# A change to a kernel

A Trainium2 kernel in raw Bass. Each change is traced through the code before it is run; then its result is given, and at the end why.

## The inputs

The reference program's inputs, by name, type and shape:

~~~text
x: float32 [8, 512, 256]
ctx_1024: float32 [8, 1024, 256]
mask_BxSxS2_bk1: bool [8, 512, 1024]
L0_xattn_Wq: float32 [256, 256]
L0_xattn_bq: float32 [256]
L0_xattn_Wk: float32 [256, 256]
L0_xattn_bk: float32 [256]
L0_xattn_Wv: float32 [256, 256]
L0_xattn_bv: float32 [256]
L0_xattn_Wo: float32 [256, 256]
L0_xattn_bo: float32 [256]
L0_ffn_Ws1: float32 [256, 1024]
L0_ffn_bs1: float32 [1024]
L0_ffn_Ws2: float32 [512, 256]
L0_ffn_bs2: float32 [256]
L0_ffn_We1: float32 [12, 256, 1536]
L0_ffn_be1: float32 [12, 1536]
L0_ffn_We2: float32 [12, 768, 256]
L0_ffn_be2: float32 [12, 256]
L0_ffn_Wr: float32 [256, 12]
L0_ffn_br: float32 [12]
~~~

## The kernel

This version passes the check below. Parts that the changes do not touch are left out, as marked.

~~~python
# ... lines 1 to 6 stand in the diff
P = 128
B, TQ, TK, D = 8, 512, 1024, 256
H, DH = 16, 16
LEFT = 2
QT = TQ // P
DT = D // P
N = B * TQ
NT = N // P
KC = 256
NPAIR = H // 2
PARTS = 4
GROUPS = H // 4
E, HS, HR = 12, 512, 768
TAU = 1.5
# ... lines 21 to 27 stand in the diff
    LEFT_OVER = ("scattered", "rows_out", "ratio", "meta_link", "meta")
    ONLY_MASKED = ("mask_loaded", "mask_ready", "negm", "odd_last", "xn2_saved")
    def __init__(self, nc, ctx, name, chunks, buffers, masked, before=None):
        self.name, self.chunks, self.buffers, self.masked = name, chunks, buffers, masked
        c = len(chunks)
        self.nc_ = c
        self.per = dict(
# ... lines 35 to 37 left out
            qstk_w=32, qs_loaded=128, kstk_w=32 * c, kz_loaded=(96 if masked else 128) * c,
            s_mm=32 * c, max_done=32 * c, negm=1, mT_mm=1, mT_ready=1, m_saved=16, m_rows=32,
            st_mm=32 * c, exp_done=32 * c, pv_mm=8 * c, oT_ready=4, oX_mm=4, rec=4, on_ready=4,
            onT_mm=2, onT_set=2, o_mm=2, res_ready=1, x1_done=2, ln2_link=2, ve2=1, rstd2=1,
# ... lines 42 to 52 stand in the diff
                                                                B - LEFT if n in self.LEFT_OVER else B)
                          for n in self.per}
    def start_ahead(self, eng):
        for n, s in self.sem.items():
            if self.ahead[n]:
                eng.sem_inc(s, self.ahead[n])
    def until(self, eng, name, count, alone=False):
        if isinstance(count, int) and count <= 0:
            return
        eng.wait_ge(self.sem[name], count + self.ahead[name])
        if alone and not isinstance(count, int):
            eng.sem_inc(self.passed, 1)
    def of(self, name, b, k):
        return b * self.per[name] + k
BANKS = 3
# ... lines 68 to 74 stand in the diff
    def sb(name, shape, dt):
        return ctx.enter_context(nc.sbuf_tensor(f"{path.name}_{name}", shape, dt))
# ... lines 77 to 85 left out
    cbuf = sb("cbuf", [P, 2, D], FP32)
# ... lines 87 to 90 left out
    NV = C if general else 2
    Qs = [sb(f"Qs{u}", [P, NPAIR, TQ], FP16) for u in range(NB)]
    Kz = [sb(f"Kz{u}", [P, NPAIR, 2, KC], FP16) for u in range(nk)]
    V = [sb(f"V{u}", [P, 2, H, 32], FP32) for u in range(NV)]
    NPT = 4 if general else 8
    PT = sb("PT", [P, NPT, TQ], FP32)
    mx = sb("mx", [P, QT, H, C], FP32)
    negm = sb("negm", [P, 2, QT, H], FP32)
# ... lines 99 to 117 left out
    if not general:
        WORDS, LASTW = TK // 4, KC // 4
# ... lines 120 to 124 left out
        worst = sb("worst", [P, WORDS], I32)
        most = sb("most", [P, 1], FP32)
        odd_row = sb("odd_row", [P, 1], FP32)
    if general:
        xn2 = sb("xn2", [P, QT, DX], FP32)
        mask8 = sb("mask8", [P, QT, TK], U8)
        maskb = sb("maskb", [P, QT, TK], BF16)
    psS = [ctx.enter_context(nc.psum_tensor(f"{path.name}_psS{i}", [P, 512], FP32)) for i in range(2)]
    psT = [ctx.enter_context(nc.psum_tensor(f"{path.name}_psT{i}", [P, 512], FP32)) for i in range(2)]
    psV = ctx.enter_context(nc.psum_tensor(f"{path.name}_psV", [P, 512], FP32))
    psM = [ctx.enter_context(nc.psum_tensor(f"{path.name}_psM{i}", [P, 512], FP32)) for i in range(BANKS)]
    qstk, kstk = scratch["qstk"], scratch["kstk"]
    x_v = io["x"].rearrange("b (t p) d -> b p t d", p=P)
    c_v = io["ctx"].rearrange("b (c t p) d -> b c p t d", p=P, t=2)
# ... lines 139 to 146 left out
    def xn2_of(b):
        return xn2 if general else keep["xn2"][:, b * QT:(b + 1) * QT, :]
    def two(b):
        return 0 if general else b % 2
    def real(b):
# ... lines 152 to 157 stand in the diff
    def _(sp):
        def until_sp(name, count):
            until(sp, name, count, alone=True)
        def load_x(b):
            until_sp("xn_ready", of("xn_ready", b, 0))
            sp.dma_start(xbuf[:], x_v[b]).then_inc(sem["x_loaded"], 16)
        def load_ctx(b, i):
            until_sp("cT_mm", of("cT_mm", b, i))
            sp.dma_start(cbuf[:], c_v[b, path.chunks[i]]).then_inc(sem["ctx_loaded"], 16)
# ... lines 167 to 170 left out
        def write_q(b):
            until_sp("qs_loaded", of("qs_loaded", b, 0))
            for part, (tile, done) in enumerate(((qh, "qh"), (ql, "ql"))):
                until_sp(done, of(done, b, DT))
                sp.dma_start(qstk[part].rearrange("(o p) q -> p o q", p=P), tile[:]).then_inc(sem["qstk_w"], 16)
        def stack_q(b):
            until_sp("qstk_w", of("qstk_w", b, 32))
            until_sp("st_mm", of("st_mm", b - NB + 1, 0))
            for j in range(2):
                for s, part in enumerate((0, 1, 0)):
                    r = 64 * j + DH * s
                    src = qstk[part].rearrange("(t j r) q -> j r t q", j=2, r=DH)
                    sp.dma_start(qs(b)[r:r + DH, :, :], src[j]).then_inc(sem["qs_loaded"], 16)
                r = 64 * j + 48
                sp.dma_start(qs(b)[r:r + 1, :, :], scratch["zero_row"][:, 0:NPAIR, :]).then_inc(sem["qs_loaded"], 16)
        def write_k(b, i):
            n = sem_per["kz_loaded"] // C
            until_sp("kz_loaded", of("kz_loaded", b, n * i))
            for part, (tile, done) in enumerate(((kh, "kh"), (kl, "kl"))):
                until_sp(done, of(done, b, i + 1))
                sp.dma_start(kstk[part].rearrange("(o p) k -> p o k", p=P), tile[:]).then_inc(sem["kstk_w"], 16)
        def stack_k(b, i):
            until_sp("kstk_w", of("kstk_w", b, 32 * (i + 1)))
            until_sp("st_mm", of("st_mm", b - NB + 1, 0))
            for j in range(2):
                for s, part in enumerate((0, 0, 1)):
                    r = 64 * j + DH * s
                    src = kstk[part].rearrange("(t j r) k -> j r t k", j=2, r=DH)
                    sp.dma_start(kz(b, i)[r:r + DH, :, j, :], src[j]).then_inc(sem["kz_loaded"], 16)
                if not general:
                    r = 64 * j + 49
                    row = scratch["kmask"][b:b + 1, path.chunks[i] * KC:(path.chunks[i] + 1) * KC]
                    sp.dma_start(kz(b, i)[r:r + MASK_ROWS, :, j, :],
                                 row.unsqueeze(1).to_broadcast([MASK_ROWS, NPAIR, KC])).then_inc(sem["kz_loaded"], 16)
        def extra_rows():
            until_sp("cleared", 1)
            for j in range(2):
                r = 64 * j + 48
                for tile in Qs:
                    sp.dma_start(tile[r:r + DH, :, :], scratch["q_rows"].unsqueeze(1).to_broadcast([DH, NPAIR, TQ]))\
                        .then_inc(sem["extras"], 16)
                for tile in Kz:
                    sp.dma_start(tile[r:r + DH, :, j, :],
                                 scratch["k_rows"].unsqueeze(1).to_broadcast([DH, NPAIR, KC])).then_inc(sem["extras"], 16)
# ... lines 215 to 223 left out
        def save_xn2(b):
            until_sp("xn2_ready", of("xn2_ready", b, 1))
            sp.dma_start(keep["xn2"][:, bass.ds(b * QT, QT), 0:D], xn2[:, :, 0:D]).then_inc(sem["xn2_saved"], 16)
        def load_words(b):
            until_sp("odd_link", of("odd_link", b, 0))
            sp.dma_start(words[:].bitcast(U8), m_v[b]).then_inc(sem["words_loaded"], 16)
            sp.dma_start(shown[:].bitcast(U8), io["mask"][b, 0, TK - KC:TK].partition_broadcast(P))\
                .then_inc(sem["words_loaded"], 16)
        if general:
            extra_rows()
            until_sp("extras", sem_per["extras"])
# ... lines 235 to 250 left out
        def slot(b):
# ... lines 252 to 259 left out
            if real(b + 3):
                load_ctx(b + 3, 0)
            if real(b + 2):
                stack_q(b + 2)
            if b >= 0 and real(b + 1):
                load_words(b + 1)
# ... lines 266 to 279 stand in the diff
        down = dict(b=0, n=0, end=0)
        across = dict(b=0, n=0, end=0, share=0, turn=0)
# ... lines 282 to 303 left out
        def transposes(what, b, src, done, reader, these=range(DT)):
# ... lines 305 to 307 left out
                    mm = nc.tensor.transpose(ps[:, t * P:(t + 1) * P], src[:, t, dt * P:(dt + 1) * P], keep["ident"][:])
# ... lines 309 to 316 left out
        def x_T(b, dt):
            until(pe, "xn_ready", of("xn_ready", b, 1))
            transposes("xT", b, xn, "xT_mm", "xT_set", [dt])
        def c_T(b, i):
            until(pe, "ctx_loaded", of("ctx_loaded", b, 16 * (i + 1)))
            ps = misc("cT", b, "cT_set", i + 1)
            for dt in range(DT):
                for t in range(2):
                    mm = nc.tensor.transpose(ps[:, dt * KC + t * P:dt * KC + (t + 1) * P],
                                             cbuf[:, t, dt * P:(dt + 1) * P], keep["ident"][:])
            mm.then_inc(sem["cT_mm"], 1)
        def q_proj(b, o):
            until(pe, "xT_set", of("xT_set", b, 2))
            ps = misc(f"Q{o}", b, "ql", o + 1)
            nc.tensor.matmul(ps[:], keep["Wq"][:, 0, o * P:(o + 1) * P], xT[:, 0, :], start=True, stop=False)
            step()
            nc.tensor.matmul(ps[:], keep["Wq"][:, 1, o * P:(o + 1) * P], xT[:, 1, :], start=False, stop=True)\
                .then_inc(sem["q_mm"], 1)
        def k_proj(b, i):
            until(pe, "cT_set", of("cT_set", b, i + 1))
            ps = misc("K", b, "kl", i + 1)
            for o in range(DT):
                if o:
                    step()
                mm = product(ps[:, o * KC:(o + 1) * KC], w_cols("Wk", o * P, P), lambda dt: cT[:, dt, :])
            mm.then_inc(sem["k_mm"], 1)
        def v_proj(b, i):
            ps = misc("V", b, "v_ready", i + 1)
            for t in range(2):
                if t:
                    step()
                mm = product(ps[:, t * D:(t + 1) * D], lambda dt: cT[:, dt, t * P:(t + 1) * P], w_cols("Wv", 0, D))
            mm.then_inc(sem["v_mm"], 1)
        def scores(b, n):
# ... lines 351 to 355 left out
            if general:
                for j in range(2):
                    mm = nc.tensor.matmul(out[:, j * KC:(j + 1) * KC], keep["negI"][:],
                                          maskb[:, t, c * KC:(c + 1) * KC], start=False, stop=(j == 1))
            mm.then_inc(sem["s_mm"], 1)
# ... lines 361 to 369 stand in the diff
                until(pe, "max_done", of("max_done", b, 32))
            else:
                until(pe, "negm", of("negm", b, 1))
            ps = misc("mT", b, "mT_ready")
            for t in range(QT):
                mm = nc.tensor.transpose(ps[0:H, t * P:(t + 1) * P], negm[:, two(b), t, :], keep["ident"][:])
# ... lines 376 to 406 left out
                mm = nc.tensor.transpose(ps[:, t * P:(t + 1) * P], oT[:, g % 2, t * P:(t + 1) * P], keep["ident"][:])
# ... lines 408 to 467 left out
        def slot(b):
# ... lines 469 to 482 left out
                    one_score_T()
                    one_score()
# ... lines 485 to 490 stand in the diff
            step()
# ... lines 492 to 510 stand in the diff
                x2_T(b - 2)
            weigh(b - 1, 7)
# ... lines 513 to 522 left out
            step()
            if real(b - 1):
# ... lines 525 to 540 stand in the diff
            if real(b - 1):
                on_T(b - 1)
# ... lines 543 to 560 left out
            rest()
            if b == B:
# ... lines 563 to 569 stand in the diff
        def copy_T(what, dst, b, dt, done):
            nc.scalar.activation(dst[:, dt, :], psM[MISC[f"{what}{dt}"]][:], ACT.Copy).then_inc(sem[done], 1)
        def set_xT(b, dt):
            until(act, "q_mm", of("q_mm", b, 0))
            until(act, "xT_mm", of("xT_mm", b, dt + 1))
            copy_T("xT", xT, b, dt, "xT_set")
        def set_cT(b, i):
            until(act, "v_mm", of("v_mm", b, i))
            until(act, "cT_mm", of("cT_mm", b, i + 1))
            nc.scalar.activation(cT[:].rearrange("p a k -> p (a k)"), psM[MISC["cT"]][:], ACT.Copy).then_inc(sem["cT_set"], 1)
        def q_high(b, o):
            until(act, "qstk_w", of("qstk_w", b, 0))
            until(act, "q_mm", of("q_mm", b, o + 1))
            nc.scalar.activation(qh[:, o, :], psM[MISC[f"Q{o}"]][:], ACT.Identity, bias=keep["bqk"][:, o:o + 1])\
                .then_inc(sem["qh"], 1)
        def k_high(b, i):
            until(act, "kstk_w", of("kstk_w", b, 32 * i))
            until(act, "k_mm", of("k_mm", b, i + 1))
            for o in range(DT):
                ins = nc.scalar.activation(kh[:, o, :], psM[MISC["K"]][:, o * KC:(o + 1) * KC], ACT.Identity,
                                           bias=keep["bqk"][:, 2 + o:3 + o])
            ins.then_inc(sem["kh"], 1)
        def max_T(b):
            until(act, "m_rows", of("m_rows", b, 0))
            until(act, "mT_mm", of("mT_mm", b, 1))
            nc.scalar.activation(mT16[:], psM[MISC["mT"]][0:H, :], ACT.Copy).then_inc(sem["mT_ready"], 1)
        def exps(b, k, these=range(4)):
            for i in these:
# ... lines 598 to 601 left out
                nc.scalar.activation(PT[:, n % NPT, :], psT[n % 2][:], ACT.Exp).then_inc(sem["exp_done"], 1)
        def out_T(b, g):
            until(act, "oX_mm", of("oX_mm", b, g - 1))
            until(act, "pv_mm", of("pv_mm", b, 2 * C * (g + 1)))
            nc.scalar.activation(oT[:, g % 2, :], psV[:], ACT.Copy).then_inc(sem["oT_ready"], 1)
# ... lines 607 to 640 left out
        def slot(b):
# ... lines 642 to 644 left out
                        exps(batch, n // 4, [n % 4])
            exp(b - 1, 23, 24)
# ... lines 647 to 667 stand in the diff
                set_x2T(b - 2, 0)
            exp(b, 1)
# ... lines 670 to 672 left out
                out_T(b - 1, 3)
            exp(b, 2, 3, 4, 5, 6, 7, 8)
# ... lines 675 to 684 stand in the diff
            exp(b, 13)
            if real(b - 1):
                set_onT(b - 1, 1)
            exp(b, 14, 15, 16)
# ... lines 689 to 695 stand in the diff
        ahead = dict(b=None, n=0, left=0)
        def one_maximum():
            if ahead["left"]:
                maximum(ahead["b"], ahead["n"])
                ahead.update(n=ahead["n"] + 1, left=ahead["left"] - 1)
        def moments(b, src, st, mom, link):
            for t in range(QT):
                ins = nc.vector.bn_stats(st[:, t, :], src[:, t, :])
            ins.then_inc(sem[link], 1)
            until(dve, link, of(link, b, 1), alone=True)
            for t in range(QT):
                ins = nc.vector.bn_aggr(mom[:, t, :], st[:, t, :])
            ins.then_inc(sem[link], 1)
        def normalise(src, mom, rs, dst):
            for t in range(QT):
                ins = nc.vector.tensor_scalar(dst[:, t, 0:D], src[:, t, :], mom[:, t, 0:1], rs[:, t:t + 1],
                                              ALU.subtract, ALU.mult)
            return ins
        def ln1_moments(b):
            until(dve, "x_loaded", of("x_loaded", b, 16), alone=True)
            moments(b, xbuf, stats, mv, "ln1_link")
        def ln1(b):
            until(dve, "rstd1", of("rstd1", b, 1))
            until(dve, "xT_mm", of("xT_mm", b, 0))
            normalise(xbuf, mv, rstd, xn).then_inc(sem["xn_ready"], 1)
        def q_low(b, o):
            until(dve, "qstk_w", of("qstk_w", b, 0))
            until(dve, "qh", of("qh", b, o + 1))
            nc.vector.scalar_tensor_tensor(ql[:, o, :], psM[MISC[f"Q{o}"]][:], keep["bqk"][:, o:o + 1], qh[:, o, :],
                                           ALU.add, ALU.subtract).then_inc(sem["ql"], 1)
        def k_low(b, i):
            until(dve, "kstk_w", of("kstk_w", b, 32 * i))
            until(dve, "kh", of("kh", b, i + 1))
            for o in range(DT):
                ins = nc.vector.scalar_tensor_tensor(kl[:, o, :], psM[MISC["K"]][:, o * KC:(o + 1) * KC],
                                                     keep["bqk"][:, 2 + o:3 + o], kh[:, o, :], ALU.add, ALU.subtract)
            ins.then_inc(sem["kl"], 1)
        def v_bias(b, i):
            until(dve, "pv_mm", of("pv_mm", b - (0 if general else NV - 1), 0))
            until(dve, "v_mm", of("v_mm", b, i + 1))
            for t in range(2):
                ins = nc.vector.tensor_tensor(vs(b, i)[:, t, :, 0:DH],
                                              psM[MISC["V"]][:, t * D:(t + 1) * D].rearrange("p (h r) -> p h r", h=H),
                                              keep["bv"][:].rearrange("p (h r) -> p h r", h=H), ALU.add)
            ins.then_inc(sem["v_ready"], 1)
# ... lines 741 to 755 left out
                                        AX.X, ALU.max, negate=True).then_inc(sem["negm"], 1)
# ... lines 757 to 787 left out
                                    keep["br"][:].unsqueeze(1).to_broadcast([P, QT, E]), ALU.add).then_inc(sem["rt_link"], 1)
        def route(b, beside=None):
# ... lines 790 to 809 left out
            ins.then_inc(sem["rt_link"], 1)
# ... lines 811 to 814 left out
        def places(b):
# ... lines 816 to 823 left out
            for k in range(2):
                ins = nc.vector.tensor_tensor(picked[:, k, :, :], place[:], keep["pick"][:, k, bass.ds(b * QT, QT), :], ALU.mult)
            ins.then_inc(sem["place_link"], 1)
# ... lines 827 to 837 left out
        def odd_keys(b):
# ... lines 839 to 844 left out
            nc.vector.tensor_tensor(diff[:, WORDS - LASTW:], sums[:, WORDS - LASTW:], shown4[:], ALU.bitwise_xor)\
                .then_inc(sem["odd_link"], 1)
# ... lines 847 to 854 stand in the diff
                until(dve, "st_mm", of("st_mm", b, 0))
                nc.vector.tensor_copy(maskb[:], mask8[:]).then_inc(sem["mask_ready"], 1)
                ln1_moments(b)
                ln1(b)
# ... lines 859 to 877 left out
        def slot(b):
            def begin(k):
                if real(b + 1):
                    ahead.update(b=b + 1, n=sum(SCORES[:k]), left=SCORES[k])
# ... lines 882 to 889 stand in the diff
            begin(0)
# ... lines 891 to 901 left out
            if real(b - 2):
# ... lines 903 to 915 stand in the diff
            if real(b - 1):
# ... lines 917 to 927 left out
            if real(b - 2):
# ... lines 929 to 939 stand in the diff
            if real(b):
# ... lines 941 to 949 left out
            if b == B - 1:
# ... lines 951 to 959 stand in the diff
        def rstd_of(b, mom, link, rs, done, half):
            until(pool, link, of(link, b, 2))
# ... lines 962 to 964 left out
            nc.gpsimd.tensor_tensor(rs[:], rs[:], keep["minus_half"][:], ALU.pow).then_inc(sem[done], 1)
        def res_bias(b):
            until(pool, "res_loaded", of("res_loaded", b, 16))
            for t in range(QT):
                ins = nc.gpsimd.tensor_tensor(xres[:, t, :], xres[:, t, :], keep["bo"][:], ALU.add)
            ins.then_inc(sem["res_ready"], 1)
        def keep_x1(b):
            until(pool, "x1_done", of("x1_done", b, 2))
            for t in range(QT):
                ins = nc.gpsimd.tensor_tensor(keep["acc"][:, bass.ds(b * QT + t, 1), :].rearrange("p o d -> p (o d)"),
                                              xres[:, t, :], keep["bs2"][:], ALU.add)
            ins.then_inc(sem["acc_done"], 1)
        def scatter(b):
            until(pool, "place_link", of("place_link", b, 5), alone=True)
            for t in range(QT):
                for k in range(2):
                    pool.indirect_dma_start(out=scratch["xs"][:, :],
                                            out_offset=bass.IndirectOffsetOnAxis(ap=pos[two(b)][:, k, t:t + 1], axis=0),
                                            in_=xn2_of(b)[:, t, :], in_offset=None, bounds_check=X_ROWS - 1)\
                        .then_inc(sem["scattered"], 16)
        def meta(b):
            rows = xn2_of(b)
# ... lines 987 to 989 left out
            nc.gpsimd.tensor_copy(rows[:, :, D + 3], keep["tok"][:, now])
            nc.gpsimd.tensor_scalar(mix[0][:], ratios[:], 1.0, None, ALU.add).then_inc(sem["meta_link"], 1)
            until(pool, "meta_link", of("meta_link", b, 1), alone=True)
            nc.gpsimd.tensor_tensor(mix[1][:], mix[0][:], keep["minus_one"][:, 0:QT], ALU.pow).then_inc(sem["meta_link"], 1)
            until(pool, "meta_link", of("meta_link", b, 2))
            nc.gpsimd.tensor_tensor(mix[2][:], ratios[:], mix[1][:], ALU.mult).then_inc(sem["meta"], 1)
            until(pool, "meta", of("meta", b, 1), alone=True)
            nc.gpsimd.tensor_copy(rows[:, :, D + 1], mix[2][:])
            nc.gpsimd.tensor_tensor(rows[:, :, D + 2], mix[1][:], mix[2][:], ALU.subtract).then_inc(sem["meta"], 1)
# ... lines 999 to 1008 left out
        def rstd1(b):
# ... lines 1010 to 1028 stand in the diff
                rstd2_(b)
                keep_x1(b)
# ... lines 1031 to 1034 left out
        def slot(b):
# ... lines 1036 to 1045 left out
            if real(b - 4) and not left_over(b - 4):
                rows_out(b - 4)
# ... lines 1048 to 1150 stand in the diff
    keep = {}
    for w, n in (("Wq", D), ("Wk", D), ("Wv", D), ("Wo", D), ("Wr", E)):
        keep[w] = sb(w, [P, DT, n], FP32)
    keep["bqk"] = sb("bqk", [P, 4], FP32)
    for v, n in (("bv", D), ("bo", D), ("bs2", D), ("br", E)):
        keep[v] = sb(v, [P, n], FP32)
    keep["ident"] = sb("ident", [P, P], FP32)
    keep["negI"] = sb("negI", [P, P], BF16)
    keep["ones16"] = sb("ones16", [P, P], FP16)
    keep["ones32"] = sb("ones32", [P, 1], FP32)
    keep["below"] = sb("below", [P, P], FP16)
    keep["region"] = sb("region", [P, E], FP32)
    keep["next_row"] = sb("next_row", [P, E], FP32)
    keep["row"] = sb("row", [P, 2, NT], FP32)
    keep["iota_i"] = sb("iota_i", [P, E], I32)
    keep["iota_e"] = sb("iota_e", [P, E], FP32)
    keep["minus_half"] = sb("minus_half", [P, QT], FP32)
    keep["acc"] = sb("acc", [P, NT, D], FP32)
    keep["xn2"] = sb("xn2", [P, NT, DX], FP32)
    keep["topf"] = sb("topf", [P, NT, 2], FP32)
    keep["tok"] = sb("tok", [P, NT], I32)
    keep["minus_one"] = sb("minus_one", [P, LEFT * QT], FP32)
# ... lines 1173 to 1176 left out
def scratch_tensors(nc):
    def dram(name, shape, dt):
        return nc.dram_tensor(name, shape, dt).ap()
    return dict(qstk=dram("qstk", [2, D, TQ], FP16), kstk=dram("kstk", [2, D, KC], FP16),
                xs=dram("expert_in", [X_ROWS, DX], FP32),
                max_rows=dram("max_rows", [H, TQ], FP16), kmask=dram("kmask_rows", [B, TK], FP16), q_rows=dram("q_rows", [DH, TQ], FP16),
                k_rows=dram("k_rows", [DH, KC], FP16), zero_row=dram("zero_row", [1, NPAIR, TQ], FP16))
NB = 256
NBT = NB // P
NBLK = (2 * N + E * (NB - 1)) // NB
REGION = N + NB
X_ROWS = E * REGION + NB
# ... lines 1189 to 1199 left out
        self.per = dict(x_loaded=16, xT_mm=1, xh=1, xl=1, h_mm=pairs, gelu=pairs, act=pairs, acth=pairs,
                        actl=pairs, y_mm=1, y_ready=1, meta_loaded=16, w_link=1, w_set=1, t_link=2, t_set=1, y_scaled=1, added=16 * NBT, row_done=1)
        self.ahead = dict(self.per, added=0)
        self.passed = ctx.enter_context(nc.semaphore(f"{name}_passed"))
        self.sem = {n: ctx.enter_context(nc.semaphore(f"{name}_{n}")) for n in self.per}
    start_ahead, until, of = Path.start_ahead, Path.until, Path.of
# ... lines 1206 to 1209 left out
def feed_forward(nc, io, keep, scratch, shared, expert):
    ctx = ExitStack()
    def sb(name, shape, dt):
        return ctx.enter_context(nc.sbuf_tensor(f"ff_{name}", shape, dt))
    def semaphore(name):
        return ctx.enter_context(nc.semaphore(f"ff_{name}"))
# ... lines 1216 to 1282 left out
    link, cleared, zeroed = semaphore("link"), semaphore("cleared"), semaphore("zeroed")
    scattered, last_ready = semaphore("scattered"), semaphore("last_ready")
# ... lines 1285 to 1291 left out
    stored = semaphore("stored")
# ... lines 1293 to 1295 left out
    def of(stage, name, m, k=0):
# ... lines 1297 to 1299 left out
    def experts(eng, before, body, piece=None):
# ... lines 1301 to 1339 left out
    block = ctx.enter_context(nc.Block())
# ... lines 1341 to 1344 left out
        def until(stage, name, count):
            stage.until(sp, name, count, alone=True)
        def load_shared(m):
            until(shared, "xT_mm", of(shared, "xT_mm", m))
            sp.dma_start(xrow[shared][:], keep["xn2"][:, bass.ds(m * NBT, NBT), 0:D]).then_inc(shared.sem["x_loaded"], 16)
# ... lines 1350 to 1405 left out
        nc.gpsimd.tensor_copy(last[:, :, D + 3], keep["tok"][:, now])
        nc.gpsimd.tensor_scalar(mix[0][:], ratio[:], 1.0, None, ALU.add).then_inc(meta_link, 1)
        pool.wait_ge(meta_link, 1)
        nc.gpsimd.tensor_tensor(mix[1][:], mix[0][:], keep["minus_one"][:], ALU.pow).then_inc(meta_link, 1)
# ... lines 1410 to 1459 left out
            mm = nc.tensor.transpose(psB[:, 72 * i:72 * i + n], b_raw[0:n, i, :], keep["ident"][0:n, 0:n])
# ... lines 1461 to 1501 left out
                mm = nc.tensor.matmul(psB[:, 256 + t * E:256 + (t + 1) * E], keep["below" if s == t else "ones16"][:],
                                      chosen[:, s, :], start=(s == 0), stop=(s == t))
# ... lines 1504 to 1508 left out
                mm = nc.tensor.matmul(psB[:, 320 + e * NBT + j:321 + e * NBT + j], passed_by[:, q, e, :], keep["ones16"][:, 0:1],
                                      start=(t == 0), stop=(q == len(LISTS) - 1 or LISTS[q + 1][0] > j))
# ... lines 1511 to 1522 left out
        for hi, lo, src in shared_parts:
# ... lines 1524 to 1534 left out
        def ffn(stage, m, gate_bias, more, beside=None):
# ... lines 1536 to 1587 left out
    def _(dve):
# ... lines 1589 to 1594 left out
        for i, (hi, lo, src) in enumerate(shared_parts):
# ... lines 1596 to 1616 left out
            nc.vector.tensor_copy(tokf[:], keep["tok"][:, 0:SEEN])
# ... lines 1618 to 1644 left out
        def ffn(stage, m, bias, more, result, beside=None):
# ... lines 1646 to 1693 left out
        def row_weights(n, j):
# ... lines 1695 to 1698 left out
            if j == 4:
                expert.until(dve, "w_link", of(expert, "w_link", n, 1), alone=True)
                expert.until(dve, "y_scaled", of(expert, "y_scaled", n), alone=True)
                nc.vector.tensor_tensor(wrow[:], eq[:], rowmeta[:, :, 1], ALU.add).then_inc(expert.sem["w_set"], 1)
# ... lines 1703 to 1708 left out
        def expert_rows(e):
            def rows(n):
                expert.until(dve, "y_scaled", of(expert, "y_scaled", n))
                for i in range(NBT):
                    ins = nc.vector.tensor_tensor(ysb[:, i, :], psY[i][:, 0:D], b2[:, bass.ds(e, 1), :].rearrange("p o d -> p (o d)"), ALU.add)
# ... lines 1714 to 1716 left out
            nc.vector.tensor_copy(e_now[:], keep["iota_e"][:, bass.ds(e, 1)])
# ... lines 1718 to 1723 left out
def xattn_moe(nc, io):
    ctx = ExitStack()
    with ctx:
        keep, scratch = keep_tensors(nc, ctx), scratch_tensors(nc)
# ... lines 1728 to 1735 stand in the diff
        feed_forward(nc, io, keep, scratch, shared, expert)
_INS = dict(x="x", ctx="ctx_1024", mask="mask_BxSxS2_bk1", Wq="L0_xattn_Wq", bq="L0_xattn_bq", Wk="L0_xattn_Wk",
            bk="L0_xattn_bk", Wv="L0_xattn_Wv", bv="L0_xattn_bv", Wo="L0_xattn_Wo", bo="L0_xattn_bo",
            Ws1="L0_ffn_Ws1", bs1="L0_ffn_bs1", Ws2="L0_ffn_Ws2", bs2="L0_ffn_bs2", We1="L0_ffn_We1",
            be1="L0_ffn_be1", We2="L0_ffn_We2", be2="L0_ffn_be2", Wr="L0_ffn_Wr", br="L0_ffn_br")
def kernel(**inputs):
# ... lines 1742 to 1746 left out
    arrays, io = {}, {}
    for short, name in _INS.items():
        a = _np.ascontiguousarray(inputs[name])
        arrays[f"in_{name}_dram"] = a
        io[short] = nc.dram_tensor(f"in_{name}_dram", a.shape, _mybir.dt.from_np(a.dtype), kind="ExternalInput").ap()
    io["out"] = nc.dram_tensor("out_0_dram", (B, TQ, D), FP32, kind="ExternalOutput").ap()
# ... lines 1753 to 1755 left out
~~~

## The check

Each version is built for the chip and then run in the instruction-level simulator with its race detector on. The run must end, and the outputs must be finite and agree with the reference within bounds. A version can fail by a data race, a semaphore race, a deadlock, NaN or inf, wrong values, a read of memory that it has not written, or a refusal by the build. The simulator fills memory that was never written with NaN and refuses most reads of bytes that still belong to an earlier tile.

## Change 1, to the kernel above

~~~diff
--- before.py
+++ after.py
@@ -1,6 +1,7 @@
 import concourse.bass as bass
 from concourse import mybir
 from contextlib import ExitStack
+import struct
 FP32, FP16, BF16 = mybir.dt.float32, mybir.dt.float16, mybir.dt.bfloat16
 I32, U32, U8 = mybir.dt.int32, mybir.dt.uint32, mybir.dt.uint8
 ALU, ACT, AX = mybir.AluOpType, mybir.ActivationFunctionType, mybir.AxisListType
@@ -21,7 +22,8 @@
 DX = D + 8
 EPS = 1e-5
 MASKED = -60000.0
-MASK_ROWS = 14
+MASK_ROWS = 15
+ONES_PAIR = struct.unpack('f', struct.pack('I', 0x3C003C00))[0]
 NEG = -1e30
 class Path:
     ONCE = ("cleared", "extras", "began")
@@ -42,11 +44,11 @@
             xn2_ready=1, xn2_saved=16, acc_done=1, x2T_mm=2, x2_set=2, r_mm=1, rt_link=5,
             picks_ready=1, rank_mm=1, place_link=5, scattered=16 * 2 * QT, rows_out=1, ratio=1, meta_link=2, meta=2,
             words_loaded=32, summed=QT - 1, odd_link=2,
-            odd_last=1, worst=1, began=1, cleared=1, extras=16 * 2 * (buffers + max(buffers, c)))
+            odd_last=1, worst=1, began=1 if masked else buffers + 1, cleared=1 if masked else buffers, extras=16 * 2 * (buffers + max(buffers, c)))
         if before is None:
             self.passed = ctx.enter_context(nc.semaphore(f"{name}_passed"))
             self.sem = {n: ctx.enter_context(nc.semaphore(f"{name}_{n}")) for n in self.per}
-            self.ahead = dict(self.per, scattered=0)
+            self.ahead = {n: self.per[n] if n in self.ONLY_MASKED else 0 for n in self.per}
         else:
             self.passed, self.sem = before.passed, before.sem
             self.ahead = {n: before.ahead[n] + before.per[n] * (0 if n in self.ONLY_MASKED else 1 if n in self.ONCE else
@@ -68,7 +70,7 @@
 MISC = dict(oX1=2, mT=0, xT0=0, xT1=1, Q0=0, Q1=2, x2T0=1, x2T1=1, oX2=1, R=0, oX3=2, V=1, cT=0, K=0, onT0=2, onT1=2, O0=1,
             rank=2, O1=0, oX0=1, odd=2)
 SCORES = (0, 4, 5, 5, 4, 5, 5, 4)
-def attention(nc, path, io, keep, scratch):
+def attention(nc, path, io, keep, scratch, stages=()):
     ctx = ExitStack()
     C, NB, general = path.nc_, path.buffers, path.masked
     sem, until, of, sem_per = path.sem, path.until, path.of, path.per
@@ -152,6 +154,18 @@
         return 0 <= b < B
     def left_over(b):
         return not general and b >= B - LEFT
+    if not general:
+        names = ["Wq", "Wk", "Wv", "Wo"]
+        raw = {w: PT[:, i, :].rearrange("p (o d) -> p o d", o=DT) for i, w in enumerate(names)}
+        kmask = PT[0:B, 4, :].bitcast(FP16)
+        mask_row = PT[0:B, 5, 0:TK // 4].bitcast(U8)
+        raw_b = PT[0:4, 6, 0:P]
+        rows = PT[0:DH, 7, :].bitcast(FP16)
+        region_i = negm[:].rearrange("p u t h -> p (u t h)").bitcast(I32)[:, 0:E]
+        raw_loaded = {w: ctx.enter_context(nc.semaphore(f"{w}_loaded")) for w in names}
+        names_of = ("bv_loaded", "row_loaded", "bias_loaded", "small", "consts", "rows_set", "kmask_set", "link", "stored",
+                    "ident_set", "w_mm", "w_set", "bias_mm", "bias_set")
+        (bv_loaded, row_loaded, bias_loaded, small, consts, rows_set, kmask_set, link, stored, ident_set, w_mm, w_set, bias_mm, bias_set) = (ctx.enter_context(nc.semaphore(f"first_{n}")) for n in names_of)
     nc.disable_value_cache = general
     block = ctx.enter_context(nc.Block())
     @block.sync
@@ -266,14 +280,45 @@
             if real(b + 2):
                 write_k(b + 2, 0)
                 stack_k(b + 2, 0)
+        def load_raw(w):
+            sp.dma_start(raw[w], io[w].rearrange("(o p) d -> p o d", p=P)).then_inc(raw_loaded[w], 16)
         load_x(0)
-        load_ctx(0, 0)
+        load_raw("Wq")
+        for i, v in enumerate(("bq", "bk")):
+            sp.dma_start(raw_b[2 * i:2 * i + 2, :], io[v].rearrange("(o p) -> o p", p=P)).then_inc(bias_loaded, 16)
+        load_raw("Wv")
+        sp.dma_start(keep["bv"][:], io["bv"].partition_broadcast(P)).then_inc(bv_loaded, 16)
+        sp.wait_ge(rows_set, 1)
+        sp.dma_start(scratch["zero_row"], rows[1:2, 512:1024].unsqueeze(1).to_broadcast([1, NPAIR, TQ])).then_inc(stored, 16)
+        sp.dma_start(scratch["q_rows"], rows[:, 0:512]).then_inc(stored, 16)
+        sp.dma_start(scratch["k_rows"], rows[:, 512:512 + KC]).then_inc(stored, 16)
+        sp.wait_ge(kmask_set, 1)
+        sp.dma_start(scratch["kmask"], kmask).then_inc(stored, 16)
+        load_x(1)
+        load_ctx(1, 0)
+        write_k(0, 0)
+        write_q(0)
+        sp.wait_ge(stored, 64)
+        until_sp("cleared", 1)
+        stack_k(0, 0)
+        stack_q(0)
+        load_raw("Wo")
+        sp.dma_start(keep["Wr"][:], io["Wr"].rearrange("(t p) e -> p t e", p=P)).then_inc(small, 16)
+        for v in ("bo", "bs2", "br"):
+            sp.dma_start(keep[v][:], io[v].partition_broadcast(P)).then_inc(small, 16)
+        load_x(2)
+        load_ctx(2, 0)
         load_words(0)
-        load_x(1)
-        extra_rows()
-        until_sp("extras", sem_per["extras"])
-        for b in range(-2, B + 1):
+        write_k(1, 0)
+        write_q(1)
+        until_sp("cleared", NB)
+        stack_k(1, 0)
+        stack_q(1)
+        load_x(3)
+        for b in range(B + 1):
             slot(b)
+        for stage in stages:
+            stage.start_ahead(sp)
     @block.tensor
     def _(pe):
         held = [None] * BANKS
@@ -361,9 +406,8 @@
         def stacks_ready(b):
             until(pe, "qs_loaded", of("qs_loaded", b + 1, 0))
             until(pe, "kz_loaded", of("kz_loaded", b + 1, 0))
-            if general or b == 0:
+            if general:
                 until(pe, "extras", sem_per["extras"])
-            if general:
                 until(pe, "mask_ready", of("mask_ready", b, 1))
         def m_T(b):
             if C == 1:
@@ -485,6 +529,7 @@
             def weigh(batch, k):
                 if real(batch):
                     weighted(batch, k)
+            ahead = b >= 0 and real(b + 2)
             begin(0)
             if real(b - 1):
                 o_X(b - 1, 1)
@@ -492,19 +537,19 @@
             if real(b):
                 m_T(b)
             step()
-            if real(b + 2):
+            if ahead:
                 x_T(b + 2, 0)
             weigh(b - 1, 5)
             step()
             rest()
             begin(1)
-            if real(b + 2):
+            if ahead:
                 x_T(b + 2, 1)
                 q_proj(b + 2, 0)
             weigh(b - 1, 6)
             rest()
             begin(2)
-            if real(b + 2):
+            if ahead:
                 q_proj(b + 2, 1)
             step()
             if real(b - 2):
@@ -525,16 +570,16 @@
                 o_X(b - 1, 3)
             rest()
             begin(4)
-            if real(b + 1):
+            if b >= 0 and real(b + 1):
                 v_proj(b + 1, 0)
             step()
             weigh(b, 1)
             step()
-            if real(b + 2):
+            if ahead:
                 c_T(b + 2, 0)
             rest()
             begin(5)
-            if real(b + 2):
+            if ahead:
                 k_proj(b + 2, 0)
             step()
             weigh(b, 2)
@@ -563,7 +608,40 @@
                 until(pe, "odd_last", 2)
                 nc.tensor.matmul(misc("odd", B - 1, "odd_last", 5 - B)[0:1, 0:1], odd_row[:], keep["ones32"][:], start=True,
                                  stop=True).then_inc(sem["odd_last"], 1)
-        for b in range(-2, B + 2):
+        def weight_T(i, out):
+            pe.wait_ge(raw_loaded[names[i]], 16)
+            if i > 1:
+                pe.wait_ge(w_set, i - 1)
+            for dt in range(DT):
+                for o in range(DT):
+                    mm = nc.tensor.transpose(out[:, dt * D + o * P:dt * D + (o + 1) * P],
+                                             raw[names[i]][:, o, dt * P:(dt + 1) * P], keep["ident"][:])
+            mm.then_inc(w_mm, 1)
+        pe.wait_ge(ident_set, 1)
+        pe.wait_ge(bias_loaded, 32)
+        nc.tensor.transpose(psV[:, 0:4], raw_b, keep["ident"][0:4, 0:4]).then_inc(bias_mm, 1)
+        weight_T(0, psT[0])
+        weight_T(1, psT[1])
+        c_T(0, 0)
+        pe.wait_ge(w_set, 2)
+        k_proj(0, 0)
+        x_T(0, 0)
+        x_T(0, 1)
+        q_proj(0, 0)
+        q_proj(0, 1)
+        weight_T(2, psT[0])
+        pe.wait_ge(w_set, 3)
+        v_proj(0, 0)
+        c_T(1, 0)
+        k_proj(1, 0)
+        x_T(1, 0)
+        x_T(1, 1)
+        q_proj(1, 0)
+        q_proj(1, 1)
+        weight_T(3, psT[1])
+        pe.wait_ge(small, 16 * 4)
+        pe.wait_ge(w_set, 4)
+        for b in range(-1, B + 2):
             slot(b)
     @block.scalar
     def _(act):
@@ -647,21 +725,22 @@
             if real(b):
                 max_T(b)
             exp(b - 1, 25)
-            if real(b + 2):
+            ahead = b >= 0 and real(b + 2)
+            if ahead:
                 set_xT(b + 2, 0)
             if real(b - 1):
                 out_T(b - 1, 2)
             exp(b - 1, 26, 27)
-            if real(b + 2):
+            if ahead:
                 set_xT(b + 2, 1)
             exp(b - 1, 28)
             if real(b - 3) and not left_over(b - 3):
                 ratio(b - 3)
             exp(b - 1, 29)
-            if real(b + 2):
+            if ahead:
                 q_high(b + 2, 0)
             exp(b - 1, 30, 31)
-            if real(b + 2):
+            if ahead:
                 q_high(b + 2, 1)
             exp(b, 0)
             if real(b - 2):
@@ -675,10 +754,10 @@
             if real(b):
                 out_T(b, 0)
             exp(b, 9)
-            if real(b + 2):
+            if ahead:
                 set_cT(b + 2, 0)
             exp(b, 10, 11, 12)
-            if real(b + 2):
+            if ahead:
                 k_high(b + 2, 0)
             if real(b - 1):
                 set_onT(b - 1, 0)
@@ -689,7 +768,34 @@
             if real(b):
                 out_T(b, 1)
             exp(b, 17, 18, 19, 20, 21, 22)
-        for b in range(-2, B + 2):
+        def set_weight(i, src):
+            act.wait_ge(w_mm, i + 1)
+            nc.scalar.activation(keep[names[i]][:].rearrange("p a d -> p (a d)"), src[:], ACT.Copy,
+                                 scale=DH ** -0.5 if names[i] == "Wq" else 1.0).then_inc(w_set, 1)
+        act.dma_start(cbuf[:], c_v[0, path.chunks[0]]).then_inc(sem["ctx_loaded"], 16)
+        act.dma_start(raw["Wk"], io["Wk"].rearrange("(o p) d -> p o d", p=P)).then_inc(raw_loaded["Wk"], 16)
+        act.dma_start(mask_row, io["mask"][:, 0, :]).then_inc(row_loaded, 16)
+        act.wait_ge(bias_mm, 1)
+        nc.scalar.activation(keep["bqk"][:, 0:2], psV[:, 0:2], ACT.Copy, scale=DH ** -0.5)
+        nc.scalar.activation(keep["bqk"][:, 2:4], psV[:, 2:4], ACT.Copy).then_inc(bias_set, 1)
+        act.wait_ge(bias_set, 1)
+        set_weight(0, psT[0])
+        set_weight(1, psT[1])
+        set_cT(0, 0)
+        k_high(0, 0)
+        set_xT(0, 0)
+        set_xT(0, 1)
+        q_high(0, 0)
+        q_high(0, 1)
+        set_weight(2, psT[0])
+        set_cT(1, 0)
+        k_high(1, 0)
+        set_xT(1, 0)
+        set_xT(1, 1)
+        q_high(1, 0)
+        q_high(1, 1)
+        set_weight(3, psT[1])
+        for b in range(-1, B + 2):
             slot(b)
     @block.vector
     def _(dve):
@@ -847,8 +953,39 @@
             until(dve, "odd_link", of("odd_link", b, 2))
             nc.vector.tensor_tensor(worst[:], worst[:], diff[:], ALU.bitwise_or).then_inc(sem["worst"], 1)
             until(dve, "worst", of("worst", b, 1))
+        def clear(u):
+            nc.vector.memset(Qs[u][:].rearrange("p t q -> p (t q)").bitcast(FP32), ONES_PAIR)
+            both = Kz[u][:].rearrange("p t j k -> p t (j k)").bitcast(FP32)
+            nc.vector.memset(both, 0.0).then_inc(sem["began"], 1)
+            until(dve, "began", u + 1)
+            nc.vector.memset(both[32:64, :, 0:KC // 2], ONES_PAIR)
+            nc.vector.memset(both[96:128, :, KC // 2:KC], ONES_PAIR).then_inc(sem["cleared"], 1)
+        if not general:
+            clear(0)
+            dve.wait_ge(row_loaded, 16)
+            nc.vector.tensor_scalar(kmask, mask_row, MASKED, None, ALU.mult).then_inc(kmask_set, 1)
+            for tile in V:
+                nc.vector.memset(tile[:, :, :, DH + 1:32], 0.0)
+                nc.vector.memset(tile[:, :, :, DH:DH + 1], 1.0)
+            ln1_moments(0)
+            ln1(0)
+            dve.wait_ge(bias_set, 1)
+            k_low(0, 0)
+            q_low(0, 0)
+            q_low(0, 1)
+            dve.wait_ge(bv_loaded, 16)
+            v_bias(0, 0)
+            ln1_moments(1)
+            clear(1)
+            ln1(1)
+            k_low(1, 0)
+            q_low(1, 0)
+            q_low(1, 1)
+            clear(2)
+            dve.wait_ge(small, 16 * 4)
+            dve.wait_ge(consts, 1)
         nc.vector.tensor_copy(keep["next_row"][:], keep["region"][:]).then_inc(sem["began"], 1)
-        until(dve, "began", 1)
+        until(dve, "began", sem_per["began"])
         if general:
             with dve.Fori(0, B) as b:
                 until(dve, "mask_loaded", of("mask_loaded", b, 16))
@@ -882,8 +1019,6 @@
             def rest():
                 while ahead["left"]:
                     one_maximum()
-            if b == -1:
-                until(dve, "cleared", 1)
             if b == B + 1:
                 until(dve, "odd_last", 3)
                 nc.vector.tensor_copy(keep["odd_i"][:], psM[MISC["odd"]][0:1, 0:1]).then_inc(sem["odd_last"], 1)
@@ -903,13 +1038,14 @@
                 ln2(b - 2)
             rest()
             begin(2)
-            if real(b + 2):
+            ahead_two = b >= 0 and real(b + 2)
+            if ahead_two:
                 q_low(b + 2, 0)
             one_maximum()
             one_maximum()
             if real(b + 3):
                 ln1_moments(b + 3)
-            if real(b + 2):
+            if ahead_two:
                 q_low(b + 2, 1)
             rest()
             begin(3)
@@ -929,11 +1065,11 @@
                 route(b - 2, one_maximum)
             rest()
             begin(5)
-            if real(b + 1):
+            if b >= 0 and real(b + 1):
                 v_bias(b + 1, 0)
             rest()
             begin(6)
-            if real(b + 2):
+            if ahead_two:
                 k_low(b + 2, 0)
             one_maximum()
             one_maximum()
@@ -951,9 +1087,7 @@
                 nc.vector.tensor_reduce(most[:], worst[:], AX.X, ALU.max).then_inc(sem["odd_last"], 1)
                 until(dve, "odd_last", 1)
                 nc.vector.tensor_scalar(odd_row[:], most[:], 0.0, None, ALU.not_equal).then_inc(sem["odd_last"], 1)
-        ln1_moments(0)
-        ln1(0)
-        for b in range(-2, B + 2):
+        for b in range(-1, B + 2):
             slot(b)
     @block.gpsimd
     def _(pool):
@@ -1010,19 +1144,38 @@
             rstd_of(b, mv, "ln1_link", rstd, "rstd1", "ve1")
         def rstd2_(b):
             rstd_of(b, mv2, "ln2_link", rstd2, "rstd2", "ve2")
+        def constants():
+            nc.gpsimd.memset(keep["minus_half"][:], -0.5)
+            nc.gpsimd.memset(keep["ident"][:], 0.0).then_inc(link, 1)
+            pool.wait_ge(link, 1)
+            nc.gpsimd.affine_select(out=keep["ident"][:], in_=keep["ident"][:], compare_op=ALU.not_equal, fill=1.0,
+                                    base=0, pattern=[[-1, P]], channel_multiplier=1).then_inc(ident_set, 1)
+            nc.gpsimd.memset(rows[:, 512:1024], 0.0)
+            nc.gpsimd.memset(rows[:, 0:512], 1.0).then_inc(link, 1)
+            pool.wait_ge(link, 2)
+            nc.gpsimd.memset(rows[0:1, 0:512], 0.0)
+            nc.gpsimd.memset(rows[0:1, 512:512 + KC], 1.0).then_inc(rows_set, 1)
+            nc.gpsimd.memset(keep["minus_one"][:], -1.0)
+            nc.gpsimd.iota(keep["tok"][:], pattern=[[P, NT]], base=0, channel_multiplier=1)
+            nc.gpsimd.iota(region_i, pattern=[[REGION, E]], base=0, channel_multiplier=0)
+            nc.gpsimd.memset(keep["ones32"][:], 1.0)
+            nc.gpsimd.memset(keep["ones16"][:], 1.0)
+            nc.gpsimd.iota(keep["iota_i"][:], pattern=[[1, E]], base=0, channel_multiplier=0).then_inc(link, 1)
+            pool.wait_ge(link, 3)
+            pool.wait_ge(ident_set, 1)
+            nc.gpsimd.affine_select(out=keep["below"][:], in_=keep["ones16"][:], compare_op=ALU.is_gt, fill=0.0,
+                                    base=0, pattern=[[1, P]], channel_multiplier=-1)
+            nc.gpsimd.tensor_copy(keep["iota_e"][:], keep["iota_i"][:])
+            nc.gpsimd.tensor_copy(keep["region"][:], region_i)
+            nc.gpsimd.tensor_scalar(keep["negI"][:], keep["ident"][:], NEG, None, ALU.mult).then_inc(consts, 1)
         if general:
             nc.gpsimd.memset(xn2[:, :, D + 4:DX], 0.0)
-        else:
-            rstd1(0)
-            nc.gpsimd.memset(worst[:], 0)
-            nc.gpsimd.memset(keep["xn2"][:, :, D + 4:DX], 0.0)
-        for tile in Kz:
-            nc.gpsimd.memset(tile[:], 0.0)
-        for tile in V:
-            nc.gpsimd.memset(tile[:, :, :, DH + 1:32], 0.0)
-            ins = nc.gpsimd.memset(tile[:, :, :, DH:DH + 1], 1.0)
-        ins.then_inc(sem["cleared"], 1)
-        if general:
+            for tile in Kz:
+                nc.gpsimd.memset(tile[:], 0.0)
+            for tile in V:
+                nc.gpsimd.memset(tile[:, :, :, DH + 1:32], 0.0)
+                ins = nc.gpsimd.memset(tile[:, :, :, DH:DH + 1], 1.0)
+            ins.then_inc(sem["cleared"], 1)
             with pool.Fori(0, B) as b:
                 rstd1(b)
                 res_bias(b)
@@ -1048,103 +1201,17 @@
             if real(b - 3) and not left_over(b - 3):
                 meta(b - 3)
                 scatter(b - 3)
-        for b in range(-2, B + 2):
+        constants()
+        rstd1(0)
+        nc.gpsimd.memset(worst[:], 0)
+        nc.gpsimd.memset(keep["xn2"][:, :, D + 4:DX], 0.0)
+        rstd1(1)
+        pool.wait_ge(small, 16 * 4)
+        for b in range(-1, B + 2):
             slot(b)
         rows_out(B - LEFT - 1)
     nc.disable_value_cache = False
     ctx.close()
-def setup(nc, ctx, io, keep, scratch, path_list):
-    inner = ExitStack()
-    def sb(name, shape, dt):
-        return inner.enter_context(nc.sbuf_tensor(f"setup_{name}", shape, dt))
-    def sem(name):
-        return ctx.enter_context(nc.semaphore(f"setup_{name}"))
-    names = ["Wq", "Wk", "Wv", "Wo"]
-    raw = [sb(f"raw{w}", [P, DT, D], FP32) for w in names]
-    raw_b = sb("raw_b", [4, P], FP32)
-    mask_row = sb("mask_row", [B, TK], U8)
-    kmask = sb("kmask", [B, TK], FP16)
-    rows = sb("rows", [DH, 1024], FP16)
-    region_i = sb("region_i", [P, E], I32)
-    psA = [inner.enter_context(nc.psum_tensor(f"setup_ps{i}", [P, 512], FP32)) for i in range(2)]
-    loaded, consts, w_mm, w_set = sem("loaded"), sem("consts"), sem("w_mm"), sem("w_set")
-    link, stored, dve_link = sem("link"), sem("stored"), sem("dve_link")
-    small = sem("small")
-    block = inner.enter_context(nc.Block())
-    @block.sync
-    def _(sp):
-        for i, w in enumerate(names):
-            sp.dma_start(raw[i][:], io[w].rearrange("(o p) d -> p o d", p=P)).then_inc(loaded, 16)
-        sp.dma_start(keep["Wr"][:], io["Wr"].rearrange("(t p) e -> p t e", p=P)).then_inc(small, 16)
-        sp.dma_start(mask_row[:], io["mask"][:, 0, :]).then_inc(small, 16)
-        for i, v in enumerate(("bq", "bk")):
-            sp.dma_start(raw_b[2 * i:2 * i + 2, :], io[v].rearrange("(o p) -> o p", p=P)).then_inc(small, 16)
-        for v in ("bv", "bo", "bs2", "br"):
-            sp.dma_start(keep[v][:], io[v].partition_broadcast(P)).then_inc(small, 16)
-        sp.wait_ge(dve_link, 1)
-        sp.dma_start(scratch["kmask"], kmask[:]).then_inc(stored, 16)
-        sp.wait_ge(consts, 1)
-        sp.dma_start(scratch["q_rows"], rows[:, 0:512]).then_inc(stored, 16)
-        sp.dma_start(scratch["k_rows"], rows[:, 512:512 + KC]).then_inc(stored, 16)
-        sp.dma_start(scratch["zero_row"], rows[1:2, 512:1024].unsqueeze(1).to_broadcast([1, NPAIR, TQ]))\
-            .then_inc(stored, 16)
-        sp.wait_ge(small, 16 * 8)
-        sp.wait_ge(stored, 64)
-    @block.gpsimd
-    def _(pool):
-        nc.gpsimd.memset(rows[:, 0:512], 1.0)
-        nc.gpsimd.memset(rows[:, 512:1024], 0.0).then_inc(link, 1)
-        pool.wait_ge(link, 1)
-        nc.gpsimd.memset(rows[0:1, 0:512], 0.0)
-        nc.gpsimd.memset(rows[0:1, 512:512 + KC], 1.0).then_inc(consts, 1)
-        nc.gpsimd.memset(keep["minus_half"][:], -0.5)
-        nc.gpsimd.memset(keep["minus_one"][:], -1.0)
-        nc.gpsimd.iota(keep["tok"][:], pattern=[[P, NT]], base=0, channel_multiplier=1)
-        nc.gpsimd.iota(region_i[:], pattern=[[REGION, E]], base=0, channel_multiplier=0).then_inc(link, 1)
-        nc.gpsimd.memset(keep["ones16"][:], 1.0)
-        nc.gpsimd.memset(keep["ones32"][:], 1.0)
-        nc.gpsimd.memset(keep["ident"][:], 0.0).then_inc(link, 1)
-        nc.gpsimd.iota(keep["iota_i"][:], pattern=[[1, E]], base=0, channel_multiplier=0).then_inc(link, 1)
-        pool.wait_ge(link, 4)
-        nc.gpsimd.affine_select(out=keep["ident"][:], in_=keep["ident"][:], compare_op=ALU.not_equal, fill=1.0,
-                                base=0, pattern=[[-1, P]], channel_multiplier=1).then_inc(consts, 1)
-        nc.gpsimd.affine_select(out=keep["below"][:], in_=keep["ones16"][:], compare_op=ALU.is_gt, fill=0.0,
-                                base=0, pattern=[[1, P]], channel_multiplier=-1)
-        nc.gpsimd.tensor_copy(keep["iota_e"][:], keep["iota_i"][:])
-        nc.gpsimd.tensor_copy(keep["region"][:], region_i[:])
-        pool.wait_ge(consts, 2)
-        nc.gpsimd.tensor_scalar(keep["negI"][:], keep["ident"][:], NEG, None, ALU.mult)
-    @block.tensor
-    def _(pe):
-        for path in path_list:
-            path.start_ahead(pe)
-        pe.wait_ge(consts, 2)
-        pe.wait_ge(loaded, 16 * 4)
-        for i in range(4):
-            if i >= 2:
-                pe.wait_ge(w_set, i - 1)
-            for dt in range(DT):
-                for o in range(DT):
-                    mm = nc.tensor.transpose(psA[i % 2][:, dt * D + o * P:dt * D + (o + 1) * P],
-                                             raw[i][:, o, dt * P:(dt + 1) * P], keep["ident"][:])
-            mm.then_inc(w_mm, 1)
-        pe.wait_ge(small, 16 * 8)
-        pe.wait_ge(w_set, 3)
-        nc.tensor.transpose(psA[0][:, 0:4], raw_b[:], keep["ident"][0:4, 0:4]).then_inc(w_mm, 1)
-    @block.scalar
-    def _(act):
-        for i, w in enumerate(names):
-            act.wait_ge(w_mm, i + 1)
-            nc.scalar.activation(keep[w][:].rearrange("p a d -> p (a d)"), psA[i % 2][:], ACT.Copy,
-                                 scale=DH ** -0.5 if w == "Wq" else 1.0).then_inc(w_set, 1)
-        act.wait_ge(w_mm, 5)
-        nc.scalar.activation(keep["bqk"][:, 0:2], psA[0][:, 0:2], ACT.Copy, scale=DH ** -0.5)
-        nc.scalar.activation(keep["bqk"][:, 2:4], psA[0][:, 2:4], ACT.Copy)
-    @block.vector
-    def _(dve):
-        dve.wait_ge(small, 16 * 8)
-        nc.vector.tensor_scalar(kmask[:], mask_row[:], MASKED, None, ALU.mult).then_inc(dve_link, 1)
-    inner.close()
 def keep_tensors(nc, ctx):
     def sb(name, shape, dt):
         return ctx.enter_context(nc.sbuf_tensor(name, shape, dt))
@@ -1728,8 +1795,7 @@
         fast = Path(nc, ctx, "fast", [TK // KC - 1], 3, False)
         whole = Path(nc, ctx, "whole", list(range(TK // KC)), 1, True, before=fast)
         shared, expert = Stage(nc, ctx, "shared", SH_PAIRS), Stage(nc, ctx, "expert", EX_PAIRS)
-        setup(nc, ctx, io, keep, scratch, [fast, shared, expert])
-        attention(nc, fast, io, keep, scratch)
+        attention(nc, fast, io, keep, scratch, [fast, shared, expert])
         odd = nc.values_load(keep["odd_i"][0:1, 0:1], min_val=0, max_val=P)
         with nc.If(odd > 0):
             attention(nc, whole, io, keep, scratch)
~~~

### Trace

1. Hunks in order:
   - `struct` import; `MASK_ROWS` 14 to 15; `ONES_PAIR`.
   - Fast `began` 1 to 4 and `cleared` 1 to 3; `ahead` becomes 0 except for `ONLY_MASKED`.
   - Aliases on `PT` (raw weights in slots 0-3, `kmask` 4, `mask_row` 5, `raw_b` 6, `rows` 7) and on `negm` (`region_i`); 18 new semaphores.
   - SP: loads and stacks for batches 0 and 1 become a prologue; `extra_rows` is dropped for fast; `start_ahead` moves to the end.
   - PE and ACT: prologues with weight transposes through `psT` and biases through `psV`; slots start at -1.
   - DVE: `clear(u)`, V memsets, LN and low halves; the `cleared` wait goes.
   - Pool: `constants()`, two `rstd1`. `setup` and its block barrier go.

2. Shapes of the aliases. `PT[:, i, :]` is 512 fp32, equal to DT*D = 512. `kmask` is 512 words as 1024 fp16 = TK. `mask_row` is 256 words as 1024 bytes. `rows` holds 1024 fp16 on 16 partitions. `region_i` takes 12 of 128 words. All fit.

3. Do the exps of batch 0 overwrite live raw data? Slots 0-3 are read by `weight_T`, and ACT waits `w_mm` up to 4 before any slot. Slots 4, 5 and 7 drain through `kmask_set` and `rows_set` into `stored` >= 64 (four DMAs of 16), on which SP waits before `stack_k(0, 0)`. PE needs `kz_loaded`, and ACT needs PE's scores. Slot 6 is closed by `act.wait_ge(bias_mm, 1)`.

4. Extra rows. `clear` fills Qs with fp16 ones, then `stack_q` puts zeros in row 64j+48, leaving 49..63 at one. That matches `q_rows`. For Kz, partitions 32:64 get ones in words 0:128 (j=0) and 96:128 in words 128:256 (j=1). The rows at 32..47 of each half are restacked, row 48 stays one, and 49..63 take `kmask` through `MASK_ROWS` = 15. The other j stays zero. A masked key gets 15 * -60000 in place of 14 * -60000, which vanishes in exp alike; an unmasked key gets 0.

5. Order of clear and stack. The ones memsets overlap the zero memset, and `until(dve, "began", u + 1)` separates them. SP waits `cleared` 1 before batch 0's stack and 3 before batch 1's; batch 2 follows later on SP. Totals: `began` 3+1 = 4 and `cleared` 3, both equal to `per`.

6. Prologue as a possible cycle.
   - SP: `rows_set` and `kmask_set` need only Pool, ACT's DMA and DVE `clear(0)`. `load_x(1)` needs `xn_ready` 1, hence Pool's `rstd1(0)`. `load_ctx(1, 0)` needs `cT_mm` 1.
   - PE: `c_T(0)` needs ident, biases, Wq and Wk, all issued earlier. `k_proj` needs `w_set` 2 and `cT_set` 1. `x_T(0,0)` reuses bank 0 after `kl` 1, from DVE after `bias_set`. `weight_T(2)` waits `w_set` 1 and `weight_T(3)` waits 3.
   - ACT `k_high(1,0)` waits `kstk_w` 32 and `q_high(1,0)` waits `qstk_w` 32, both from batch 0 writes already ahead in SP.
   - SP `write_k(1)` needs `kz_loaded` 128, from `stack_k(0)`. `until_sp("cleared", 3)` follows DVE's `q_low(1,1)`, whose `qstk_w` >= 32 comes from `write_q(0)`.
   - `load_x(3)` needs `xn_ready` 3, made in DVE's slot -1 from x batch 2, which is already loaded. No cycle.

7. PSUM. `psT[0]` is rewritten after `w_set` 1 and `psT[1]` after 3. PE waits `w_set` 4 before slots. The `psV` bias reads precede `w_set` on ACT, which itself waited `bias_set`. The printed waits cover each reuse.

8. Lost `cleared` wait: does DVE meet Pool's memset of `worst`? DVE `ln1(1)` waits `rstd1` 2, whose increment follows that memset on Pool. The Trainium skill ("GPSIMD Engine Reference") warns that cores drift between Pool instructions, but an increment waits for all eight cores, each of which runs its work in order. Covered. Region and `negm` are covered by `consts`; `bo`, `bs2`, `br` and `Wr` by `small` 64; `bv` by `bv_loaded`.

9. `ctx_loaded` has two issuers: ACT's batch 0 DMA, then SP's after `cT_mm` 1, so the increments are ordered.

10. `odd_last` keeps ahead = 1 in fast, but its increment now comes from SP after `slot(B)`. DVE in slot B-1 increments to 1 and waits for 2, so SP must finish first. Does SP's `slot(8)` need DVE work past that wait? Printed calls there all have b+1, b+2 or b+3 and are not real. The remaining SP lines (252 to 259) are left out, so a cycle cannot be shown. As a semaphore race: 2 needs both increments, and PE's 3 needs all three, so no alternative set can meet a wait.

11. Whole path: `ahead["extras"]` = 0 + 192, yet fast never raises `extras` now. Its wait is 192+160 = 352 against 160 arriving, a certain hang there. It runs only under `nc.If(odd > 0)`; the fast path is built for the ordinary mask, and nothing printed shows that the checked input is odd.

12. The new semaphores live in attention's own `ctx` and are released at `ctx.close()`, while `setup` kept its own in the outer one. If a later one in `feed_forward` received a released index with its old value, waits would pass early. The Trainium skill does not say what release does, so this stays a risk, not a finding.

13. Weighing: the prologue's orders and values close. The whole path's hang is real but conditional. Steps 10 and 12 rest on unseen lines or builder behaviour. The riskiest new access is exp writing `PT` over setup data, closed by `sp.wait_ge(stored, 64)` and the `w_mm` waits. A pass is expected, with a hang the likeliest failure.

Verdict before the run: it passes the check (chance of passing: 57 in 100).

### Result

The version deadlocked.

~~~text
DeadlockException: Deadlock detected!
simulate(): machine quiescent with 7 timeline(s) still parked — deadlock:
  Core 0: DVE waits for PE, PE waits for DVE.
  The program has branches, so an instruction said to be still to come may never run.
  Core 0: DVE is stuck at I-5207 (TensorScalarPtr, kernel.py:1089): fast_odd_last (Sem166) is 1 and must be >= 2. PE I-2877 (Matmult, kernel.py:609) would add 1, but comes 67 instructions after I-2799, where PE is stuck; 3 more instructions would add to it.
  Core 0: PE is stuck at I-2799 (EventSemaphore, just before kernel.py:353): fast_xn2_ready (Sem148) is 6 and must be >= 7. DVE I-5236 (TensorScalarPtr, kernel.py:817) would add 1, but comes 21 instructions after I-5207, where DVE is stuck; 2 more instructions would add to it.
  Core 0: PL is stuck at I-5741 (EventSemaphore, just before kernel.py:1097): fast_ln2_link (Sem145) is 12 and must be >= 14. DVE I-5221 (BNStats, kernel.py:809) would add 1, but comes 10 instructions after I-5207, where DVE is stuck; 5 more instructions would add to it.
  Core 0: ACT is stuck at I-3859 (Activation, kernel.py:649): fast_x2T_mm (Sem151) is 12 and must be >= 13. PE I-2803 (Matmult, kernel.py:353) would add 1, but comes 4 instructions after I-2799, where PE is stuck; 5 more instructions would add to it.
  Core 0: SP is stuck at I-422 (EventSemaphore, just before kernel.py:184): fast_acc_done (Sem150) is 6 and must be >= 7. PL I-5749 (TensorTensor, kernel.py:1108) would add 1, but comes 6 instructions after I-5741, where PL is stuck; 2 more instructions would add to it.
~~~

## Trying a fix

Step 10 named the wait but left its cycle open. `odd_last` is in `ONLY_MASKED`, so fast `ahead` is 1 and DVE's `until(dve, "odd_last", 1)` needs 2; its own `tensor_reduce` gives 1. The change moved `start_ahead`, which owes the other, behind SP's last slot. SP is parked on `fast_acc_done` (6, needs 7), Pool on `fast_ln2_link` (12, needs 14), whose next increment DVE issues after its parked wait. PE and ACT only follow. The repair must count from zero: the semaphore serves the fast path's own chain, so it leaves `ONLY_MASKED`; an early SP increment would merely keep a needless offset. The same slip, step 11: fast `extras` promises the whole path 192 that nothing raises, so it becomes 0.

~~~diff
--- before.py
+++ after.py
@@ -29,5 +29,5 @@
     ONCE = ("cleared", "extras", "began")
     LEFT_OVER = ("scattered", "rows_out", "ratio", "meta_link", "meta")
-    ONLY_MASKED = ("mask_loaded", "mask_ready", "negm", "odd_last", "xn2_saved")
+    ONLY_MASKED = ("mask_loaded", "mask_ready", "negm", "xn2_saved")
     def __init__(self, nc, ctx, name, chunks, buffers, masked, before=None):
         self.name, self.chunks, self.buffers, self.masked = name, chunks, buffers, masked
@@ -45,5 +45,6 @@
             picks_ready=1, rank_mm=1, place_link=5, scattered=16 * 2 * QT, rows_out=1, ratio=1, meta_link=2, meta=2,
             words_loaded=32, summed=QT - 1, odd_link=2,
-            odd_last=1, worst=1, began=1 if masked else buffers + 1, cleared=1 if masked else buffers, extras=16 * 2 * (buffers + max(buffers, c)))
+            odd_last=1, worst=1, began=1 if masked else buffers + 1, cleared=1 if masked else buffers,
+            extras=16 * 2 * (buffers + max(buffers, c)) if masked else 0)
         if before is None:
             self.passed = ctx.enter_context(nc.semaphore(f"{name}_passed"))
~~~

DVE's first wait becomes 1, met by its own reduction; PE then needs 2, DVE 3, each supplied by the instruction just before it in the chain. The whole path then waits for 160 on `extras`, which its own loads give. Its `odd_last` offset becomes 8, likely unread there. The remaining risk is what the deadlock hid: the tail, and semaphores released at `ctx.close()` that `feed_forward` may receive again. A pass is the likelier outcome. Chance of passing: 77 in 100.

The patched version passed the check.

The run confirms that the deadlock goes once `odd_last` counts from 0; the patched version was not run on a chip. This cures the fault, adds no order and keeps the whole change. The `extras` hunk was not tested alone, and nothing printed shows that the check enters `nc.If(odd > 0)`, so it rests on arithmetic. Seeding the fast path ahead of SP's slots would also have broken the cycle (not run), so counting from zero was not the only repair.

## Why change 1 failed

The rule, from `until`, is that a wait asks for `count + self.ahead[name]`, so whoever owes the offset must be able to pay it without anything behind that wait. In the passing kernel `odd_last` had the same offset, but `path.start_ahead(pe)` paid it in `setup`, before attention began. Semaphore waits work the same way on a chip, so the failing version would hang too (not run).

The trace in hindsight. Step 10 reached the right wait and wrote that "SP must finish first", then left the question open because SP's other lines are not printed. It did not ask what those lines must do for batches already under way.

Printed code pointed to the cycle. `res_bias` and `keep_x1` use one `xres` tile for every batch, so batch 7's residual load must follow `keep_x1(6)`. In the whole path's printed Pool loop, `rstd2_(b)` stands before `keep_x1(b)`; the fast slot likely has the same order. `rstd2_` needs `ln2_link` from `ln2_moments(b - 2)`, which for batch 6 is DVE slot 8, past the wait. That SP issues this load in its last slots is likely rather than printed. Step 13 then turned an open question into a pass. Step 6 also misread one wait: `weight_T(3)` itself asks `w_set` for `i - 1`, which is 2; the wait for 3 stands earlier on PE, before `v_proj(0, 0)`, so the order that step 7 needs holds.

Step 11's arithmetic holds, and the deadlocked run did not reach that second fault; the patched version removes it by making fast's `extras` zero. Step 12's concern about released semaphores did not show: the patched version, which still creates them in attention's own `ctx`, passed.

To carry over. When the increment that seeds a semaphore moves from before a block into one of its queues, list every name whose offset is still nonzero. For each wait on such a name, check that the seeding queue can reach its increment without anything behind that wait.
